# Two transformer layers with attention, gated attention and routed expert mixtures

A Trainium2 kernel in Tile, and a series of changes to it. Each change is traced through the code, then its result is given.

The first layer runs 64 attention steps in a software pipeline inside `tc.manual_schedule`, which keeps the PE, DVE, Activation and Pool queues in the order of the code. PSUM is split by tag into eight banks, `{"s": 2, "t": 2, "o": 1, "mm": 3}`, and an `mm` slot comes free only when the last read of its tile has been done. Within that loop the `routed` and `prepare` generators normalise and rank tokens, `places0` turns the ranks into row numbers, and `scatter0` writes token rows to `x_rows` by indirect DMA. The second phase runs the first layer's experts over 39 tiles of 256 rows, and the third runs the second layer's gated attention and 32 experts over eight groups of 512 tokens. Data dependences between engines are tracked by the framework, which generates the semaphore waits.

## The inputs

The reference program's inputs, by name, type and shape:

~~~text
L0_attn_x: float32 [16, 256, 128]
L0_attn_ln_g: float32 [128]
L0_attn_ln_b: float32 [128]
L0_attn_w_qkv: float32 [1024, 128]
L0_attn_w_out: float32 [128, 512]
L0_ffn_router_w: float32 [128, 8]
L0_ffn_router_b: float32 [8]
L0_ffn_sw1: float32 [128, 256]
L0_ffn_sb1: float32 [256]
L0_ffn_sw2: float32 [256, 128]
L0_ffn_sb2: float32 [128]
L0_ffn_rw1: float32 [8, 128, 256]
L0_ffn_rb1: float32 [8, 256]
L0_ffn_rw2: float32 [8, 256, 128]
L0_ffn_rb2: float32 [8, 128]
L1_attn_ln_w: float32 [128]
L1_attn_ln_b: float32 [128]
L1_attn_uv_w: float32 [640, 128]
L1_attn_uv_b: float32 [640]
L1_attn_gamma: float32 [2, 128]
L1_attn_beta: float32 [2, 128]
L1_attn_w: float32 [127]
L1_attn_o_w: float32 [128, 256]
L1_attn_o_b: float32 [128]
L1_ffn_gate_w: float32 [32, 128]
L1_ffn_gate_bias: float32 [32]
L1_ffn_expert_gate: float32 [32, 64, 128]
L1_ffn_expert_up: float32 [32, 64, 128]
L1_ffn_expert_down: float32 [32, 128, 64]
L1_ffn_shared_gate: float32 [128, 128]
L1_ffn_shared_up: float32 [128, 128]
L1_ffn_shared_down: float32 [128, 128]
~~~

## The kernel

This version passes the check below.

~~~python
import math
from contextlib import ExitStack
import numpy as np
import concourse.bass as bass
import concourse.tile as tile
from concourse import mybir
from concourse.masks import make_identity
from concourse._compat import with_exitstack
F32 = mybir.dt.float32
I32 = mybir.dt.int32
U32 = mybir.dt.uint32
AF = mybir.ActivationFunctionType
ALU = mybir.AluOpType
AX = mybir.AxisListType
PSUM = bass.MemoryType.PSUM
P = 128
B, N, D = 16, 256, 128
T = B * N
G = 512
NG = T // G
NC = G // P
HEADS, DH = 8, 64
E0, H0 = 8, 256
E1, I1 = 32, 64
NGRP = 4
GE = E1 // NGRP
RT = 256
NT0 = 2 * T // RT + E0 - 1
W0 = 2 * H0 + 2
EPS = 1e-5
NEG = -3.4028234663852886e38
TAKEN = -(2.0 ** 127)
ROUTED = 2.5
VEC = {}
for _n, _k in (("ln_g", 1), ("ln_b", 1), ("sb1", 2), ("sb2", 1), ("ln_w1", 1), ("ln_b1", 1),
               ("ub", 2), ("bb", 1), ("bsb", 1), ("g", 2), ("gs", 2), ("be", 2), ("bes", 2), ("ob", 1)):
    VEC[_n] = (sum(k for _, k in VEC.values()), _k)
NVEC = sum(k for _, k in VEC.values())
@with_exitstack
def two_layers(ctx: ExitStack, tc: tile.TileContext, a: dict, out: bass.AP):
    nc = tc.nc
    x_d = a["x"]
    const = ctx.enter_context(tc.tile_pool(name="const", bufs=1))
    keep = ctx.enter_context(tc.tile_pool(name="keep", bufs=NG))
    small = ctx.enter_context(tc.tile_pool(name="small", bufs=4))
    ps = ctx.enter_context(tc.tile_pool(name="ps", bufs=1, space=PSUM))
    rows = ctx.enter_context(tc.tile_pool(name="rows", bufs=2, space=bass.MemoryType.DRAM))
    banks = {"s": 2, "t": 2, "o": 1, "mm": 3}
    turn = [["mm"], 0]
    def bank(tag, name):
        return ps.tile([P, G], F32, tag=tag, name=name, bufs=banks[tag])
    def mm_tile(name):
        tags, n = turn
        turn[1] += 1
        return bank(tags[n % len(tags)], name)
    def acc_tile(name):
        return bank("t", name)
    def load(name, shape, src=None, eng=None, pool=const):
        t = pool.tile(shape, F32, tag=name, name=name)
        (eng or nc.scalar).dma_start(out=t, in_=a[name] if src is None else src)
        return t
    xs = []
    for g in range(NG):
        xg = const.tile([P, NC, D], F32, tag=f"x{g}", name=f"x{g}")
        xs.append(xg)
    x_r = x_d.rearrange("(g c p) d -> g p c d", p=P, c=NC)
    nc.sync.dma_start(out=xs[0], in_=x_r[0])
    vec = load("vec", [P, NVEC])
    first = ExitStack()
    w_a = first.enter_context(tc.tile_pool(name="w_a", bufs=1))
    wv = load("wv", [P, 512], pool=w_a)
    wqk = load("wqk", [P, 512], pool=w_a)
    wqks = load("wqks", [P, 512], pool=w_a)
    cosq = load("cosq", [P, N], pool=w_a, eng=nc.sync)
    sinq = load("sinq", [P, N], pool=w_a, eng=nc.sync)
    cosk = load("cosk", [P, N], pool=w_a, eng=nc.sync)
    sink = load("sink", [P, N], pool=w_a, eng=nc.sync)
    mask = load("mask", [P, 2, N], pool=w_a, eng=nc.sync)
    wo = load("wo", [P, 4, D], pool=w_a)
    rtw = load("rtw", [P, E0])
    rtb = load("rtb", [P, NC, E0], src=a["rtb"].partition_broadcast(P))
    tie0 = load("tie0", [P, E0 * E0], src=a["tie0"].partition_broadcast(P))
    for g in range(1, NG):
        nc.sync.dma_start(out=xs[g], in_=x_r[g])
    upper = load("upper", [P, P])
    steps = load("steps", [P, T // RT], src=a["steps"].partition_broadcast(P))
    tiles = load("tiles", [P, NT0], src=a["tiles"].partition_broadcast(P))
    sw1 = load("sw1", [P, H0])
    sw2 = load("sw2", [P, 2, D])
    rb2 = load("rb2", [E0, D])
    gtw = load("gtw", [P, E1])
    gtb = load("gtb", [P, NC, E1], src=a["gtb"].partition_broadcast(P))
    tieg = load("tieg", [P, NGRP * NGRP], src=a["tieg"].partition_broadcast(P))
    def col(name, i=0):
        at = VEC[name][0] + i
        return vec[:, at : at + 1]
    ident = const.tile([P, P], F32, tag="ident", name="ident")
    make_identity(nc, ident)
    mhalf = const.tile([P, NC], F32, tag="mhalf", name="mhalf")
    nc.gpsimd.memset(mhalf, -0.5)
    ones = const.tile([P, P], F32, tag="ones", name="ones")
    nc.gpsimd.memset(ones, 1.0)
    xn_all = w_a.tile([P, NG * NC, D], F32, tag="xn_all", name="xn_all")
    r2_all = const.tile([P, NG, NC], F32, tag="r2_all", name="r2_all")
    rk_all = const.tile([P, NG * NC, E0], F32, tag="rk_all", name="rk_all")
    pr_all = const.tile([P, NG * NC, E0], F32, tag="pr_all", name="pr_all")
    w0_all = const.tile([P, NG * NC, E0], F32, tag="w0_all", name="w0_all")
    slot_w = const.tile([P, 2, NG * NC], F32, tag="slot_w", name="slot_w")
    slot_at = const.tile([P, 2, NG * NC], U32, tag="slot_at", name="slot_at")
    tile_off = const.tile([P, NT0], I32, tag="tile_off", name="tile_off")
    x_rows = rows.tile([NT0 * RT, D], F32, tag="x_rows", name="x_rows", bufs=1)
    y_rows = rows.tile([NT0 * RT, D], F32, tag="y_rows", name="y_rows", bufs=1)
    def normalise(dst, src, name):
        st = small.tile([P, NC, 6], F32, tag="bst", name=f"bst_{name}")
        mv = small.tile([P, NC, 2], F32, tag="bmv", name=f"bmv_{name}")
        for c in range(NC):
            nc.vector.bn_stats(out=st[:, c, :], in_=src[:, c, :])
        for c in range(NC):
            nc.vector.bn_aggr(out=mv[:, c, :], in_=st[:, c, :])
        ve = small.tile([P, NC], F32, tag="bve", name=f"bve_{name}")
        nc.vector.tensor_scalar(ve, mv[:, :, 1], EPS, None, ALU.add)
        rs = small.tile([P, NC], F32, tag="brs", name=f"brs_{name}")
        nc.gpsimd.tensor_tensor(rs, ve, mhalf, ALU.pow)
        for c in range(NC):
            nc.vector.tensor_scalar(
                dst[:, c, :], src[:, c, :], mv[:, c, 0:1], rs[:, c : c + 1], ALU.subtract, ALU.mult
            )
        return mv[:, :, 1], rs
    def again(r2, var, rs, name):
        ve = small.tile([P, NC], F32, tag="bve2", name=f"bve2_{name}")
        nc.vector.tensor_tensor(ve, rs, rs, ALU.mult)
        nc.vector.tensor_tensor(ve, ve, var, ALU.mult)
        nc.vector.tensor_scalar(ve, ve, EPS, None, ALU.add)
        nc.gpsimd.tensor_tensor(r2, ve, mhalf, ALU.pow)
    def scaled(dst, src, r2):
        for c in range(NC):
            nc.vector.tensor_scalar(dst[:, c, :], src[:, c, :], r2[:, c : c + 1], None, ALU.mult)
    def transposed(src, name):
        t = mm_tile(name)
        for c in range(NC):
            nc.tensor.transpose(t[:, c * P : (c + 1) * P], src[:, c, :], ident)
        return t
    def weights_transposed(w, n, pool, name):
        t = mm_tile(f"{name}_ps")
        for c in range(NC):
            nc.tensor.transpose(t[:n, c * P : (c + 1) * P], w[:, c, :], ident)
        s = pool.tile([n, G], F32, tag=name, name=name)
        nc.vector.tensor_copy(s, t[:n, :])
        return s
    def stored(wT, n, name):
        d = rows.tile([n, G], F32, tag=f"rows{n}", name=f"rows_{name}")
        nc.sync.dma_start(out=d, in_=wT)
        return d
    def before(rank, v, tie, n, name):
        v_o = v.unsqueeze(2).to_broadcast([P, NC, n, n])
        v_i = v.unsqueeze(3).to_broadcast([P, NC, n, n])
        gt = small.tile([P, NC, n, n], F32, tag=f"gt{n}", name=f"gt_{name}", bufs=2)
        eq = small.tile([P, NC, n, n], F32, tag=f"eq{n}", name=f"eq_{name}", bufs=2)
        nc.vector.tensor_tensor(gt, v_o, v_i, ALU.is_gt)
        nc.vector.tensor_tensor(eq, v_o, v_i, ALU.is_equal)
        nc.vector.tensor_tensor(
            eq.rearrange("p c i j -> p c (i j)"),
            eq.rearrange("p c i j -> p c (i j)"),
            tie.unsqueeze(1).to_broadcast([P, NC, n * n]),
            ALU.mult,
        )
        nc.vector.tensor_tensor(gt, gt, eq, ALU.add)
        nc.vector.tensor_reduce(rank, gt, AX.X, ALU.add)
    def route0(g, xnT):
        ps_r = mm_tile(f"rt_{g}")
        ps_r = ps_r[:, : NC * E0].rearrange("p (c e) -> p c e", e=E0)
        for c in range(NC):
            nc.tensor.matmul(ps_r[:, c, :], xnT[:, c * P : (c + 1) * P], rtw, start=True, stop=True)
        yield
        lg = small.tile([P, NC, E0], F32, tag="lg", name=f"lg_{g}")
        nc.vector.tensor_tensor(lg, ps_r, rtb, ALU.add)
        mx = small.tile([P, NC], F32, tag="rmx", name=f"rmx_{g}")
        nc.vector.tensor_reduce(mx, lg, AX.X, ALU.max)
        nc.vector.tensor_tensor(lg, lg, mx.unsqueeze(2).to_broadcast([P, NC, E0]), ALU.subtract)
        pr = pr_all[:, g * NC : (g + 1) * NC, :]
        nc.scalar.activation(pr, lg, AF.Exp)
        yield
        sm = small.tile([P, NC], F32, tag="rsm", name=f"rsm_{g}")
        nc.vector.tensor_reduce(sm, pr, AX.X, ALU.add)
        nc.vector.reciprocal(sm, sm)
        nc.vector.tensor_tensor(pr, pr, sm.unsqueeze(2).to_broadcast([P, NC, E0]), ALU.mult)
        before(rk_all[:, g * NC : (g + 1) * NC, :], pr, tie0, E0, f"r0_{g}")
        yield
    scattered = []
    def places0(wk):
        nch = NG * NC
        fl = lambda t: t.rearrange("p n e -> p (n e)")
        top, sel = (wk.tile([P, nch, E0], F32, tag=f"m{i}", name=f"m{i}", bufs=1) for i in range(2))
        nc.vector.tensor_scalar(fl(sel), fl(rk_all), 2.0, None, ALU.is_lt)
        nc.vector.tensor_scalar(fl(top), fl(rk_all), 0.0, None, ALU.is_equal)
        nc.vector.tensor_tensor(fl(w0_all), fl(sel), fl(pr_all), ALU.mult)
        acc = sel
        for i in range(5):
            k = 1 << i
            nxt = wk.tile([P, nch, E0], F32, tag=f"cum{i % 2}", name=f"cum{i}", bufs=1)
            nc.vector.tensor_copy(nxt[:, :k, :], acc[:, :k, :])
            nc.vector.tensor_tensor(nxt[:, k:, :], acc[:, k:, :], acc[:, : nch - k, :], ALU.add)
            acc = nxt
        ex = wk.tile([P, nch, E0], F32, tag="ex", name="ex", bufs=1)
        nc.vector.tensor_tensor(ex, acc, sel, ALU.subtract)
        pos_ps = mm_tile("pos_ps")[:, : nch * E0]
        nc.tensor.matmul(pos_ps, upper, fl(sel), start=True, stop=False)
        nc.tensor.matmul(pos_ps, ones, fl(ex), start=False, stop=True)
        cnt = mm_tile("cnt_ps")[:, :E0]
        nc.tensor.matmul(cnt, ones, acc[:, nch - 1, :], start=True, stop=True)
        ns = T // RT
        full = wk.tile([P, E0, ns], F32, tag="full", name="full", bufs=1)
        nc.vector.tensor_tensor(
            full, cnt.unsqueeze(2).to_broadcast([P, E0, ns]), steps.unsqueeze(1).to_broadcast([P, E0, ns]), ALU.is_gt
        )
        used = wk.tile([P, E0], F32, tag="used", name="used", bufs=1)
        nc.vector.tensor_reduce(used, full, AX.X, ALU.add)
        low = wk.tile([P, E0, E0], F32, tag="low", name="low", bufs=1)
        nc.vector.tensor_tensor(
            low, used.unsqueeze(1).to_broadcast([P, E0, E0]), tie0.rearrange("p (i j) -> p i j", j=E0), ALU.mult
        )
        begin = wk.tile([P, E0], F32, tag="begin", name="begin", bufs=1)
        nc.vector.tensor_reduce(begin, low, AX.X, ALU.add)
        row0 = wk.tile([P, E0], F32, tag="row0", name="row0", bufs=1)
        nc.vector.tensor_scalar(row0, begin, float(RT), None, ALU.mult)
        pos = wk.tile([P, nch, E0], F32, tag="pos", name="pos", bufs=1)
        nc.vector.tensor_tensor(
            pos, pos_ps.rearrange("p (n e) -> p n e", e=E0), row0.unsqueeze(1).to_broadcast([P, nch, E0]), ALU.add
        )
        nc.vector.tensor_tensor(fl(sel), fl(sel), fl(top), ALU.subtract)
        for s, m in enumerate((top, sel)):
            at = wk.tile([P, nch, E0], F32, tag="at", name=f"at{s}", bufs=1)
            nc.vector.tensor_tensor(at, m, pos, ALU.mult)
            atr = wk.tile([P, nch], F32, tag="atr", name=f"atr{s}", bufs=1)
            nc.vector.tensor_reduce(atr, at, AX.X, ALU.add)
            nc.vector.tensor_copy(slot_at[:, s, :], atr)
        for s, m in enumerate((top, sel)):
            nc.vector.tensor_tensor(m, m, pr_all, ALU.mult)
            nc.vector.tensor_reduce(slot_w[:, s, :], m, AX.X, ALU.add)
        le = wk.tile([P, NT0, E0], F32, tag="le", name="le", bufs=1)
        nc.vector.tensor_tensor(
            le, begin.unsqueeze(1).to_broadcast([P, NT0, E0]), tiles.unsqueeze(2).to_broadcast([P, NT0, E0]), ALU.is_le
        )
        ex_t = wk.tile([P, NT0], F32, tag="ex_t", name="ex_t", bufs=1)
        nc.vector.tensor_reduce(ex_t, le, AX.X, ALU.add)
        nc.vector.tensor_scalar(ex_t, ex_t, -1.0, None, ALU.add)
        off = wk.tile([P, NT0], F32, tag="off", name="off", bufs=1)
        nc.vector.tensor_scalar(off, ex_t, float(P), None, ALU.mult)
        nc.vector.tensor_copy(tile_off, off)
    def scatter0(n):
        for s in range(2):
            ins = nc.gpsimd.indirect_dma_start(
                out=x_rows, out_offset=bass.IndirectOffsetOnAxis(ap=slot_at[:, s, n : n + 1], axis=0),
                in_=xn_all[:, n, :], in_offset=None, bounds_check=NT0 * RT - 1, oob_is_err=True,
            )
            if scattered:
                tc.declare_no_dep(ins.ins, group="places", reason="no two of them write the same row")
            tc.add_to_no_dep_group("places", ins.ins)
            scattered.append(ins)
    yTs, xnTs = [], []
    with first as pa:
        wk = pa.enter_context(tc.tile_pool(name="wkA", bufs=2))
        def routed(g):
            xn = xn_all[:, g * NC : (g + 1) * NC, :]
            again(r2_all[:, g, :], *normalise(xn, xs[g], f"a{g}"), f"b{g}")
            yield
            t = transposed(xn, f"xnT_{g}")
            xnT = keep.tile([P, G], F32, tag="xnT", name=f"xnTs_{g}")
            nc.scalar.copy(xnT, t)
            xnTs.append(xnT)
            yield
            yield from route0(g, xnT)
        xhTs0, vs, oTs, heads = {}, {}, {}, {}
        def prepare(g):
            xh = wk.tile([P, NC, D], F32, tag="xh", name=f"xh_{g}")
            scaled(xh, xn_all[:, g * NC : (g + 1) * NC, :], r2_all[:, g, :])
            yield
            t = transposed(xh, f"xhT_{g}")
            xhT = wk.tile([P, G], F32, tag="xhT", name=f"xhTs_{g}")
            nc.scalar.activation(xhT, t, AF.Identity, bias=col("ln_b"), scale=col("ln_g"))
            xhTs0[g] = xhT
            vs[g] = wk.tile([P, NC, 512], F32, tag="v", name=f"v_{g}")
            yield
        def values(g, c):
            pv = mm_tile(f"pv_{g}_{c}")
            nc.tensor.matmul(pv, xhTs0[g][:, c * P : (c + 1) * P], wv, start=True, stop=True)
            later.append(lambda: nc.scalar.copy(vs[g][:, c, :], pv))
        def over(t):
            return t.unsqueeze(1).to_broadcast([P, 2, N])
        later, turning = [], []
        def rotated(n):
            g, hp = divmod(n, 4)
            h = slice(hp * P, (hp + 1) * P)
            pq = mm_tile(f"pq_{g}_{hp}")
            nc.tensor.matmul(pq, wqk[:, h], xhTs0[g], start=True, stop=True)
            pw = mm_tile(f"pw_{g}_{hp}")
            nc.tensor.matmul(pw, wqks[:, h], xhTs0[g], start=True, stop=True)
            heads[n] = got = []
            def half(what, cs, sn):
                r = wk.tile([P, 2, N], F32, tag=f"rot{what}", name=f"{what}_{g}_{hp}", bufs=3)
                s = wk.tile([P, 2, N], F32, tag="rots", name=f"s{what}_{g}_{hp}", bufs=3)
                nc.vector.tensor_tensor(r, pq.rearrange("p (b n) -> p b n", n=N), over(cs), ALU.mult)
                nc.vector.tensor_tensor(s, pw.rearrange("p (b n) -> p b n", n=N), over(sn), ALU.mult)
                nc.gpsimd.tensor_tensor(r, r, s, ALU.add)
                got.append(r)
            turning.extend((lambda: half("q", cosq, sinq), lambda: half("k", cosk, sink)))
        def scores(s):
            q, k = heads[s // 2]
            b = s % 2
            pr = wk.tile([P, 2, 2, N], F32, tag="pr", name=f"p_{s}", bufs=3)
            mx = small.tile([P, 4], F32, tag="amx", name=f"mx_{s}")
            nm = small.tile([P, 4], F32, tag="anm", name=f"nm_{s}")
            sp = [bank("s", f"s_{s}_{h}").rearrange("p (i j) -> p i j", j=N) for h in range(2)]
            for i in range(2):
                for h in range(2):
                    rows = slice(h * DH, (h + 1) * DH)
                    nc.tensor.matmul(
                        sp[h][:, i, :], q[rows, b, i * P : (i + 1) * P], k[rows, b, :], start=True, stop=True
                    )
            for h in range(2):
                for i in range(2):
                    nc.vector.tensor_tensor_reduce(
                        out=pr[:, h, i, :], in0=sp[h][:, i, :], in1=mask[:, i, :], scale=1.0, scalar=NEG,
                        op0=ALU.add, op1=ALU.max, accum_out=mx[:, 2 * h + i : 2 * h + i + 1],
                    )
                nc.vector.tensor_scalar(nm[:, 2 * h : 2 * h + 2], mx[:, 2 * h : 2 * h + 2], -1.0, None, ALU.mult)
            return pr, nm
        def exponentials(s, pr, nm):
            sm = small.tile([P, 4], F32, tag="asm", name=f"sm_{s}")
            for n in range(4):
                row = pr[:, n // 2, n % 2, :]
                nc.scalar.activation(
                    row, row, AF.Exp, bias=nm[:, n : n + 1], scale=1.0, accum_out=sm[:, n : n + 1]
                )
            return sm
        def divided(s, pr, sm):
            nc.vector.reciprocal(sm, sm)
            for n in range(4):
                row = pr[:, n // 2, n % 2, :]
                nc.vector.tensor_scalar(row, row, sm[:, n : n + 1], None, ALU.mult)
        def turned0(s, pr):
            tps = []
            for h in range(2):
                tp = bank("t", f"t_{s}_{h}")
                for j in range(2):
                    for i in range(2):
                        at = j * N + i * P
                        nc.tensor.transpose(tp[:, at : at + P], pr[:, h, i, j * P : (j + 1) * P], ident)
                tps.append(tp)
            return tps
        def evicted(s, tps):
            pT = wk.tile([P, 2, 2, N], F32, tag="pT", name=f"pT_{s}")
            for h in range(2):
                nc.scalar.copy(pT[:, h].rearrange("p j i -> p (j i)"), tps[h])
            return pT
        def attended(s, pT):
            g, (hp, b) = s // 8, divmod(s % 8, 2)
            if s % 8 == 0:
                oTs[g] = wk.tile([P, 4, G], F32, tag="oT", name=f"oT_{g}")
            op = bank("o", f"o_{s}")[:, :N]
            for j in range(2):
                for h in range(2):
                    nc.tensor.matmul(
                        op[h * DH : (h + 1) * DH, :],
                        vs[g][:, 2 * b + j, (2 * hp + h) * DH : (2 * hp + h + 1) * DH],
                        pT[:, h, j, :], start=(j == 0), stop=(j == 1),
                    )
            nc.scalar.copy(oTs[g][:, hp, b * N : (b + 1) * N], op)
        def project(g):
            oT = oTs.pop(g)
            yp = mm_tile(f"y0_{g}")
            for hp in range(4):
                nc.tensor.matmul(yp, wo[:, hp, :], oT[:, hp, :], start=(hp == 0), stop=(hp == 3))
            yT = keep.tile([P, G], F32, tag="yT", name=f"yT_{g}")
            nc.scalar.activation(yT, yp, AF.Identity, bias=col("sb2"))
            yTs.append(yT)
        NS = NG * 8
        sc, pTs, sms = {}, {}, {}
        order = mybir.EngineType
        with tc.manual_schedule(engines={order.PE, order.DVE, order.Activation, order.Pool}):
            routing = {g: routed(g) for g in range(NG)}
            preparing = {g: prepare(g) for g in range(NG)}
            def step(gens, g, n=1):
                if 0 <= g < NG:
                    for _ in range(n):
                        next(gens[g], None)
            step(routing, 0)
            step(preparing, 0, 2)
            rotated(0)
            for f in turning:
                f()
            turning.clear()
            step(routing, 0, 2)
            step(routing, 1)
            step(preparing, 1)
            for c in range(NC):
                values(0, c)
            for f in later:
                f()
            later.clear()
            step(routing, 0, 2)
            step(routing, 1)
            rotated(1)
            for s in range(-2, NS + 1):
                g, r = divmod(s, 8)
                if 0 <= s < NS:
                    tps = turned0(s, sc.pop(s)[0])
                if 0 <= s + 1 < NS:
                    sms[s + 1] = exponentials(s + 1, *sc[s + 1])
                if 0 <= s < NS:
                    pTs[s] = evicted(s, tps)
                for f in later:
                    f()
                later.clear()
                if turning:
                    turning.pop(0)()
                if s + 2 < NS:
                    sc[s + 2] = scores(s + 2)
                if s >= 1:
                    attended(s - 1, pTs.pop(s - 1))
                if turning:
                    turning.pop(0)()
                if 0 <= s + 1 < NS:
                    divided(s + 1, sc[s + 1][0], sms.pop(s + 1))
                if s % 2 and 2 <= (s + 5) // 2 < NS // 2:
                    rotated((s + 5) // 2)
                if s < 0:
                    step(routing, 1, 2)
                    continue
                if r == 0:
                    step(preparing, g + 1)
                if r == 2 and g:
                    project(g - 1)
                if r in (4, 6) and g + 1 < NG:
                    values(g + 1, r - 4)
                    values(g + 1, r - 3)
                if r == 6:
                    step(preparing, g + 2)
                step(routing, 2 * g + 2 + r // 4, (1, 1, 1, 2)[r % 4])
                if s == 10:
                    zero = w_a.tile([P, 2 * D], F32, tag="zero", name="zero")
                    nc.gpsimd.memset(zero, 0.0)
                    x_r0 = x_rows.rearrange("(t p c) d -> p t (c d)", p=P, c=2)
                    nc.sync.dma_start(out=x_r0, in_=zero.unsqueeze(1).to_broadcast([P, NT0, 2 * D]))
                if s == 26:
                    places0(wk)
                if 27 <= s < 59:
                    scatter0(s - 27)
            project(NG - 1)
    turn[0] = ["mm", "s", "mm", "o", "mm", "s"]
    late = ctx.enter_context(tc.tile_pool(name="late", bufs=1))
    spread = ctx.enter_context(tc.tile_pool(name="spread", bufs=4))
    uvu = load("uvu", [P, 256], pool=late, eng=nc.sync)
    uvv = load("uvv", [P, 256], pool=late, eng=nc.sync)
    uvb = load("uvb", [P, P], pool=late, eng=nc.sync)
    uvs = load("uvs", [P, P], pool=late, eng=nc.sync)
    vb = load("vb", [P, 256], src=a["vb"].partition_broadcast(P), pool=late, eng=nc.sync)
    cosr = load("cosr", [P, N], pool=late, eng=nc.sync)
    sinr = load("sinr", [P, N], pool=late, eng=nc.sync)
    biasT = load("biasT", [P, 2, N], pool=late, eng=nc.sync)
    ow = load("ow", [P, 2, D], pool=late, eng=nc.sync)
    sg = load("sg", [P, P], pool=late, eng=nc.sync)
    su = load("su", [P, P], pool=late, eng=nc.sync)
    sd = load("sd", [P, D], pool=late, eng=nc.sync)
    with ExitStack() as pb:
        wk = pb.enter_context(tc.tile_pool(name="wkB", bufs=2))
        def shared0(g):
            wT = weights_transposed(w0_all[:, g * NC : (g + 1) * NC], E0, wk, "wT0")
            yp = acc_tile(f"y1_{g}")
            nc.tensor.matmul(yp, rb2, wT, start=True, stop=False)
            for c in range(2):
                hp = mm_tile(f"hs_{g}_{c}")
                nc.tensor.matmul(hp, sw1[:, c * P : (c + 1) * P], xnTs[g], start=True, stop=True)
                h = wk.tile([P, G], F32, tag="hs", name=f"hss_{g}_{c}", bufs=4)
                nc.scalar.activation(h, hp, AF.Gelu, bias=col("sb1", c))
                nc.tensor.matmul(yp, sw2[:, c, :], h, start=False, stop=(c == 1))
            nc.vector.tensor_tensor(yTs[g], yTs[g], yp, ALU.add)
        xr = x_rows.rearrange("(t c p) d -> t p c d", p=P, c=2)
        yr = y_rows.rearrange("(t c p) d -> t p c d", p=P, c=2)
        offs = {}
        def fetched(t):
            if t % 8 == 0:
                n = min(8, NT0 - t)
                got = nc.values_load_multi_w_load_instructions(
                    tile_off[0:1, t : t + n], engines=[mybir.EngineType.SP], min_val=0, max_val=(E0 - 1) * P,
                    skip_runtime_bounds_check_because="a count of comparisons, from 0 to 7, times 128",
                )[1]
                for i in range(n):
                    offs[t + i] = got[i]
            we = wk.tile([P, W0], F32, tag="we", name=f"we_{t}", bufs=6)
            nc.sync.dma_start(out=we, in_=a["ex0"][bass.ds(offs[t], P), :])
            xt = wk.tile([P, 2, D], F32, tag="xt", name=f"xt_{t}", bufs=6)
            ins = nc.sync.dma_start(out=xt, in_=xr[t])
            for sc in scattered:
                tc.add_manual_dep(
                    ins.ins, sc.ins.name, mybir.DependencyInfo(mybir.DependencyClass.Sync, mybir.DependencyReason.DATA),
                    reason="rows from all tokens",
                )
            return we, xt
        def turned(t, we, xt):
            tp = mm_tile(f"xtT_{t}")[:, :RT]
            for c in range(2):
                nc.tensor.transpose(tp[:, c * P : (c + 1) * P], xt[:, c, :], ident)
            xT = wk.tile([P, RT], F32, tag="xT", name=f"xT_{t}", bufs=4)
            nc.vector.tensor_copy(xT, tp)
            return we, xT
        def hidden(t, we, xT):
            hp = mm_tile(f"h0_{t}").rearrange("p (c t) -> p c t", t=RT)
            h = wk.tile([P, 2, RT], F32, tag="h", name=f"h0s_{t}", bufs=4)
            for c in range(2):
                nc.tensor.matmul(hp[:, c, :], we[:, c * P : (c + 1) * P], xT, start=True, stop=True)
            for c in range(2):
                at = 2 * H0 + c
                nc.scalar.activation(h[:, c, :], hp[:, c, :], AF.Gelu, bias=we[:, at : at + 1])
            return we, h
        def down(t, we, h):
            yp = mm_tile(f"yr_{t}")[:, : 2 * D].rearrange("p (c d) -> p c d", d=D)
            for ch in range(2):
                for c in range(2):
                    nc.tensor.matmul(
                        yp[:, ch, :], h[:, c, ch * P : (ch + 1) * P], we[:, H0 + c * D : H0 + (c + 1) * D],
                        start=(c == 0), stop=(c == 1),
                    )
            y = wk.tile([P, 2, D], F32, tag="yt", name=f"yt_{t}", bufs=4)
            nc.vector.tensor_copy(y, yp)
            nc.sync.dma_start(out=yr[t], in_=y)
        for g in range(NG):
            shared0(g)
        stage = [fetched, turned, hidden, down]
        at = [0, 4, 5, 6]
        state = {}
        for t in range(NT0 + at[-1]):
            for f, d in zip(stage, at):
                i = t - d
                if 0 <= i < NT0:
                    state[i] = f(i, *state.get(i, ()))
        eg = load("eg", [P, E1 // 2, P], pool=late, eng=nc.sync)
        eu = load("eu", [P, E1 // 2, P], pool=late, eng=nc.sync)
        ed = load("ed", [P, E1 // 2, D], pool=late, eng=nc.sync)
    with ExitStack() as pc:
        wk = pc.enter_context(tc.tile_pool(name="wkC", bufs=2))
        xn1Ts, xhTs, scs = {}, {}, {}
        def finish0(g):
            yg = wk.tile([P, NC * 2, D], F32, tag="yg", name=f"yg_{g}", bufs=1)
            for c in range(NC):
                for s in range(2):
                    nc.gpsimd.indirect_dma_start(
                        out=yg[:, 2 * c + s, :], out_offset=None, in_=y_rows,
                        in_offset=bass.IndirectOffsetOnAxis(
                            ap=slot_at[:, s, g * NC + c : g * NC + c + 1], axis=0
                        ),
                        bounds_check=NT0 * RT - 1, oob_is_err=True,
                    )
            yield
            t = transposed(yTs[g].rearrange("p (c t) -> p c t", t=P), f"yt_{g}")
            nc.vector.tensor_tensor(xs[g], xs[g], t.rearrange("p (c d) -> p c d", d=D), ALU.add)
            for c in range(NC):
                for s in range(2):
                    nc.vector.scalar_tensor_tensor(
                        xs[g][:, c, :], yg[:, 2 * c + s, :], slot_w[:, s, g * NC + c : g * NC + c + 1],
                        xs[g][:, c, :], ALU.mult, ALU.add,
                    )
            yield
            xn = wk.tile([P, NC, D], F32, tag="xn", name=f"xn1_{g}")
            r2 = small.tile([P, NC], F32, tag="brs2", name=f"brs2_{g}")
            again(r2, *normalise(xn, xs[g], f"c{g}"), f"d{g}")
            nc.gpsimd.tensor_tensor(xs[g], xs[g], xn, ALU.add)
            t = transposed(xn, f"xn1T_{g}")
            xnT = wk.tile([P, G], F32, tag="xn1T", name=f"xn1Ts_{g}")
            nc.scalar.copy(xnT, t)
            xn1Ts[g] = xnT
            yield
            xh = wk.tile([P, NC, D], F32, tag="xh", name=f"xh1_{g}")
            scaled(xh, xn, r2)
            t = transposed(xh, f"xh1T_{g}")
            xhT = wk.tile([P, G], F32, tag="xh1T", name=f"xh1Ts_{g}")
            nc.scalar.activation(xhT, t, AF.Identity, bias=col("ln_b1"), scale=col("ln_w1"))
            xhTs[g] = xhT
            yield
            gl = mm_tile(f"gl_{g}")
            for c in range(NC):
                nc.tensor.matmul(
                    gl[:, c * E1 : (c + 1) * E1], xnT[:, c * P : (c + 1) * P], gtw, start=True, stop=True
                )
            sc = wk.tile([P, NC, E1], F32, tag="sc", name=f"sc_{g}")
            nc.scalar.activation(sc.rearrange("p c e -> p (c e)"), gl[:, : NC * E1], AF.Sigmoid)
            scs[g] = sc
            yield
        def route1(g):
            sc = scs[g]
            ch = small.tile([P, NC, E1], F32, tag="ch", name=f"ch_{g}")
            nc.vector.tensor_tensor(ch, sc, gtb, ALU.add)
            t8 = small.tile([P, NC * NGRP, 8], F32, tag="t8", name=f"t8_{g}")
            chg = ch.rearrange("p c (q e) -> p (c q) e", e=GE)
            for n in range(NC * NGRP):
                nc.vector.max(out=t8[:, n, :], in_=chg[:, n, :])
            gs = small.tile([P, NC, NGRP], F32, tag="gsum", name=f"gs_{g}")
            nc.vector.tensor_tensor(gs.rearrange("p c q -> p (c q)"), t8[:, :, 0], t8[:, :, 1], ALU.add)
            rk = small.tile([P, NC, NGRP], F32, tag="grk", name=f"grk_{g}")
            before(rk, gs, tieg, NGRP, f"r1_{g}")
            nc.vector.tensor_scalar(rk, rk, 2.0, None, ALU.is_lt)
            nc.vector.tensor_tensor(
                chg, chg, rk.rearrange("p c q -> p (c q)").unsqueeze(2).to_broadcast([P, NC * NGRP, GE]), ALU.mult
            )
            nc.vector.tensor_scalar(ch, ch, 0.0, None, ALU.add)
            m8 = small.tile([P, NC, 8], F32, tag="m8", name=f"m8_{g}")
            rp = small.tile([P, NC, E1], F32, tag="rp", name=f"rp_{g}")
            for c in range(NC):
                nc.vector.max(out=m8[:, c, :], in_=ch[:, c, :])
            for c in range(NC):
                nc.vector.match_replace(
                    out=rp[:, c, :], in_to_replace=m8[:, c, :], in_values=ch[:, c, :], imm_value=TAKEN
                )
            w = small.tile([P, NC, E1], F32, tag="w1", name=f"w1_{g}")
            nc.vector.scalar_tensor_tensor(w, rp, TAKEN, sc, ALU.is_equal, ALU.mult)
            sm = small.tile([P, NC], F32, tag="wsm", name=f"wsm_{g}")
            nc.vector.tensor_reduce(sm, w, AX.X, ALU.add)
            nc.vector.tensor_scalar(sm, sm, 1e-20, None, ALU.add)
            nc.vector.reciprocal(sm, sm)
            nc.vector.tensor_tensor(w, w, sm.unsqueeze(2).to_broadcast([P, NC, E1]), ALU.mult)
            nc.vector.tensor_scalar(w, w, ROUTED, None, ALU.mult)
            d = stored(weights_transposed(w, E1, wk, "wT1"), E1, f"r1_{g}")
            got = []
            pairs = d.rearrange("(n two) t -> two n t", two=2)
            for q in range(E1 // 4):
                bc = spread.tile([P, 2, G], F32, tag="bc", name=f"bc1_{g}_{q}")
                for h in range(2):
                    nc.sync.dma_start(
                        out=bc[h * I1 : (h + 1) * I1],
                        in_=pairs[h, 2 * q : 2 * q + 2, :].partition_broadcast(I1),
                    )
                got.append(bc)
            return got
        def gau(g, zp):
            xhT = xhTs[g]
            u = wk.tile([P, 2, G], F32, tag="u", name=f"u_{g}", bufs=1)
            base = []
            for what, w, b in (("b", uvb, col("bb")), ("s", uvs, col("bsb"))):
                pb_ = mm_tile(f"pb{what}_{g}")
                nc.tensor.matmul(pb_, w, xhT, start=True, stop=True)
                t = wk.tile([P, G], F32, tag=f"base{what}", name=f"base{what}_{g}", bufs=1)
                nc.scalar.activation(t, pb_, AF.Silu, bias=b)
                base.append(t)
            v = wk.tile([P, NC, 256], F32, tag="v1", name=f"v1_{g}")
            for c2 in range(NC // 2):
                pv = mm_tile(f"pv1_{g}_{c2}").rearrange("p (c e) -> p c e", e=256)
                for c in range(2):
                    at = (2 * c2 + c) * P
                    nc.tensor.matmul(pv[:, c, :], xhT[:, at : at + P], uvv, start=True, stop=True)
                vv = v[:, 2 * c2 : 2 * c2 + 2, :]
                nc.vector.tensor_tensor(vv, pv, vb.unsqueeze(1).to_broadcast([P, 2, 256]), ALU.add)
                nc.scalar.activation(vv, vv, AF.Silu)
            for e in range(2):
                pu = mm_tile(f"pu_{g}_{e}")
                nc.tensor.matmul(pu, uvu[:, e * P : (e + 1) * P], xhT, start=True, stop=True)
                nc.scalar.activation(u[:, e, :], pu, AF.Silu, bias=col("ub", e))
            qk = []
            for n in range(2):
                r = wk.tile([P, 2, N], F32, tag=f"r1{n}", name=f"r1{n}_{g}")
                s = wk.tile([P, 2, N], F32, tag="r1s", name=f"r1s{n}_{g}")
                rf, sf = (t.rearrange("p b n -> p (b n)") for t in (r, s))
                nc.vector.tensor_scalar(rf, base[0], col("g", n), col("be", n), ALU.mult, ALU.add)
                nc.vector.tensor_scalar(sf, base[1], col("gs", n), col("bes", n), ALU.mult, ALU.add)
                nc.vector.tensor_tensor(r, r, cosr.unsqueeze(1).to_broadcast([P, 2, N]), ALU.mult)
                nc.gpsimd.tensor_tensor(s, s, sinr.unsqueeze(1).to_broadcast([P, 2, N]), ALU.mult)
                nc.gpsimd.tensor_tensor(r, r, s, ALU.add)
                qk.append(r)
            q, k = qk
            gated = wk.tile([P, 2, G], F32, tag="gated", name=f"gated_{g}")
            yield
            kerns = []
            for b in range(2):
                sp = mm_tile(f"s1_{g}_{b}")
                for j in range(2):
                    nc.tensor.matmul(
                        sp[:, j * N : (j + 1) * N], k[:, b, j * P : (j + 1) * P], q[:, b, :], start=True, stop=True
                    )
                kn = wk.tile([P, 2, N], F32, tag="kn", name=f"kn_{g}_{b}")
                kf = kn.rearrange("p j i -> p (j i)")
                nc.vector.scalar_tensor_tensor(
                    kf, sp, 1.0 / math.sqrt(128.0), biasT.rearrange("p j i -> p (j i)"), ALU.mult, ALU.add
                )
                nc.vector.scalar_tensor_tensor(kf, kf, 0.0, kf, ALU.max, ALU.mult)
                kerns.append(kn)
            yield
            for b in range(2):
                op = mm_tile(f"o1_{g}_{b}").rearrange("p (e i) -> p e i", i=N)
                for e in range(2):
                    for j in range(2):
                        nc.tensor.matmul(
                            op[:, e, :], v[:, 2 * b + j, e * P : (e + 1) * P], kerns[b][:, j, :],
                            start=(j == 0), stop=(j == 1),
                        )
                at = slice(b * N, (b + 1) * N)
                nc.vector.tensor_tensor(gated[:, :, at], op, u[:, :, at], ALU.mult)
            yield
            for e in range(2):
                nc.tensor.matmul(zp, ow[:, e, :], gated[:, e, :], start=False, stop=False)
            yield
        def finish1(g, zp):
            z = wk.tile([P, G], F32, tag="z", name=f"z_{g}", bufs=1)
            nc.scalar.activation(z, zp, AF.Identity, bias=col("ob"))
            t = transposed(z.rearrange("p (c t) -> p c t", t=P), f"zt_{g}")
            o = wk.tile([P, NC, D], F32, tag="o", name=f"out_{g}")
            nc.vector.tensor_tensor(o, xs[g], t.rearrange("p (c d) -> p c d", d=D), ALU.add)
            nc.sync.dma_start(out=out.rearrange("(g c p) d -> g p c d", p=P, c=NC)[g], in_=o)
        last = None
        for _ in finish0(0):
            pass
        wT = None
        for g in range(NG):
            xnT = xn1Ts[g]
            zp = acc_tile(f"z_{g}")
            queue = []
            attention = gau(g, zp)
            if g == 0:
                wT = route1(0)
                next(attention)
                next(attention)
            wT_next = None
            coming = finish0(g + 1) if g + 1 < NG else None
            for n in range(-1, E1 // 2):
                wg, wu, wd = (sg, su, sd) if n < 0 else (eg[:, n, :], eu[:, n, :], ed[:, n, :])
                gp = mm_tile(f"g1_{g}_{n}")
                nc.tensor.matmul(gp, wg, xnT, start=True, stop=True)
                up = mm_tile(f"u1_{g}_{n}")
                nc.tensor.matmul(up, wu, xnT, start=True, stop=True)
                h = wk.tile([P, G], F32, tag="h1", name=f"h1_{g}_{n}", bufs=4)
                nc.scalar.activation(h, gp, AF.Silu)
                nc.vector.tensor_tensor(h, h, up, ALU.mult)
                if n >= 0:
                    nc.vector.tensor_tensor(h, h, wT[n // 2][:, n % 2, :], ALU.mult)
                queue.append((wd, h))
                if len(queue) > 2:
                    w, r = queue.pop(0)
                    nc.tensor.matmul(zp, w, r, start=(n == 1), stop=False)
                if n == 0 and last is not None:
                    finish1(*last)
                if n in (2, 5, 8, 11) and not (g == 0 and n < 8):
                    next(attention)
                if n in (-1, 3, 4, 6, 7) and coming is not None:
                    next(coming)
                if n == 9 and g + 1 < NG:
                    wT_next = route1(g + 1)
            for w, r in queue:
                nc.tensor.matmul(zp, w, r, start=False, stop=(r is queue[-1][1]))
            wT = wT_next
            last = (g, zp)
        finish1(*last)
def _tables():
    f = np.float32
    c = {}
    inv = (f(1.0) / (10000.0 ** (np.arange(0, DH, 2) / DH)).astype(f)).astype(f)
    t = np.arange(3 * P, dtype=f)
    ang = (t[:, None] * inv[None, :]).astype(f).astype(np.float64)
    sbase = (np.arange(0, DH, 2) + 0.4 * DH) / (1.4 * DH)
    scale = sbase[None, :] ** ((t[:, None] - 192.0) / 64.0)
    def rows(m):
        return np.ascontiguousarray(np.tile(m.T, (4, 1)).astype(f))
    sign = np.repeat([-1.0, 1.0, -1.0, 1.0], 32)[:, None].astype(f)
    q, k = slice(P, 3 * P), slice(0, 2 * P)
    c["cosq"] = rows(np.cos(ang[q]) * scale[q] * DH ** -0.5)
    c["sinq"] = rows(np.sin(ang[q]) * scale[q] * DH ** -0.5) * sign
    c["cosk"] = rows(np.cos(ang[k]) / scale[k])
    c["sink"] = rows(np.sin(ang[k]) / scale[k]) * sign
    i, j = np.arange(N)[:, None], np.arange(N)[None, :]
    m = np.where(np.abs(i - j) > P, f(NEG), f(0)).astype(f)
    c["mask"] = m.reshape(2, P, N).transpose(1, 0, 2)
    inv = (10000.0 ** (np.arange(64) / 64)).astype(f)
    ang = (np.arange(N, dtype=f)[:, None] * inv[None, :]).astype(f).astype(np.float64)
    c["cosr"] = np.tile(np.cos(ang).T, (2, 1)).astype(f)
    c["sinr"] = np.concatenate([-np.sin(ang).T, np.sin(ang).T]).astype(f)
    c["upper"] = np.triu(np.ones((P, P), f), 1)
    c["steps"], c["tiles"] = np.arange(T // RT, dtype=f) * RT, np.arange(NT0, dtype=f)
    for name, n in (("tie0", E0), ("tieg", NGRP)):
        c[name] = np.tril(np.ones((n, n), f), -1).reshape(-1)
    return {n: np.ascontiguousarray(v, dtype=f) for n, v in c.items()}
def _laid_out(v):
    d = {}
    d["x"] = v["L0_attn_x"].reshape(T, D)
    qk, vv = v["L0_attn_w_qkv"][:512], v["L0_attn_w_qkv"][512:]
    d["wqk"] = qk.T
    d["wqks"] = qk.reshape(HEADS, 2, 32, D)[:, ::-1].reshape(512, D).T
    d["wv"] = vv.T
    d["wo"] = v["L0_attn_w_out"].T.reshape(4, P, D).transpose(1, 0, 2)
    d["rtw"] = v["L0_ffn_router_w"]
    d["rtb"] = np.tile(v["L0_ffn_router_b"], (NC, 1))
    d["sw1"] = v["L0_ffn_sw1"]
    d["sw2"] = v["L0_ffn_sw2"].reshape(2, P, D).transpose(1, 0, 2)
    d["ex0"] = np.concatenate([
        v["L0_ffn_rw1"], v["L0_ffn_rw2"].reshape(E0, 2, P, D).transpose(0, 2, 1, 3).reshape(E0, P, H0),
        v["L0_ffn_rb1"].reshape(E0, 2, P).transpose(0, 2, 1)], axis=2).reshape(E0 * P, W0)
    d["rb2"] = v["L0_ffn_rb2"]
    uw, ub = v["L1_attn_uv_w"], v["L1_attn_uv_b"]
    def swap(m):
        return np.concatenate([m[64:], m[:64]])
    d["uvu"], d["uvv"] = uw[:256].T, uw[256:512].T
    d["uvb"], d["uvs"] = uw[512:].T, swap(uw[512:]).T
    d["vb"] = ub[256:512]
    w = v["L1_attn_w"]
    diagonals = np.concatenate([np.repeat(w[:1], 65), w, w, np.repeat(w[126:], 192)])
    toeplitz = np.lib.stride_tricks.sliding_window_view(diagonals[::-1], N)[::-1]
    d["biasT"] = toeplitz.reshape(2, P, N).transpose(1, 0, 2)
    d["ow"] = v["L1_attn_o_w"].T.reshape(2, P, D).transpose(1, 0, 2)
    d["gtw"] = v["L1_ffn_gate_w"].T
    d["gtb"] = np.tile(v["L1_ffn_gate_bias"], (NC, 1))
    for n, src in (("eg", "expert_gate"), ("eu", "expert_up")):
        d[n] = v["L1_ffn_" + src].reshape(E1 // 2, P, D).transpose(2, 0, 1)
    d["ed"] = v["L1_ffn_expert_down"].reshape(E1 // 2, 2, D, I1).transpose(1, 3, 0, 2).reshape(P, E1 // 2, D)
    d["sg"], d["su"] = v["L1_ffn_shared_gate"].T, v["L1_ffn_shared_up"].T
    d["sd"] = v["L1_ffn_shared_down"].T
    ga, be = v["L1_attn_gamma"], v["L1_attn_beta"]
    cols = {
        "ln_g": v["L0_attn_ln_g"], "ln_b": v["L0_attn_ln_b"], "sb1": v["L0_ffn_sb1"].reshape(2, P),
        "sb2": v["L0_ffn_sb2"], "ln_w1": v["L1_attn_ln_w"],
        "ln_b1": v["L1_attn_ln_b"], "ub": ub[:256].reshape(2, P), "bb": ub[512:], "bsb": swap(ub[512:]),
        "g": ga, "gs": np.stack([swap(r) for r in ga]), "be": be, "bes": np.stack([swap(r) for r in be]),
        "ob": v["L1_attn_o_b"],
    }
    d["vec"] = np.concatenate([cols[n].reshape(-1, P) for n in VEC]).T
    return {n: np.ascontiguousarray(m) for n, m in d.items()}
def kernel(**inputs):
    import concourse.bacc as _bacc
    from concourse.bass_utils import run_bass_kernel_spmd as _run
    arrays = {**_laid_out({n: np.asarray(m) for n, m in inputs.items()}), **_tables()}
    nc = _bacc.Bacc("TRN2", target_bir_lowering=False, num_devices=1)
    given, args = {}, {}
    for name, m in arrays.items():
        given[f"in_{name}_dram"] = m
        args[name] = nc.dram_tensor(f"in_{name}_dram", m.shape, mybir.dt.from_np(m.dtype), kind="ExternalInput").ap()
    got = nc.dram_tensor("out_0_dram", (T, D), F32, kind="ExternalOutput").ap()
    with tile.TileContext(nc) as tc:
        two_layers(tc, args, got)
    r = _run(nc, [given], core_ids=[0])
    return r.results[0]["out_0_dram"].reshape(B, N, D)
~~~

## The check

Each version is built for the chip and then run in the instruction-level simulator with its race detector on. The run must end, and the outputs must be finite and agree with the reference within bounds. A version can fail by a data race (a PSUM bank conflict among them), a semaphore race, a deadlock, NaN or inf, wrong values, a read of memory that it has not written, or a refusal by the build. The simulator fills memory that was never written with NaN and refuses most reads of bytes that still belong to an earlier tile. Tile gives a tile its slot at its first write; tiles of one tag take their slots in the order in which the code first writes them, while other ready work may be reordered; a deadlock over slots is found when the kernel is built.

## Change 1, to the kernel above

~~~diff
--- before.py
+++ after.py
@@ -194,6 +194,7 @@
         nc.vector.tensor_scalar(fl(sel), fl(rk_all), 2.0, None, ALU.is_lt)
         nc.vector.tensor_scalar(fl(top), fl(rk_all), 0.0, None, ALU.is_equal)
         nc.vector.tensor_tensor(fl(w0_all), fl(sel), fl(pr_all), ALU.mult)
+        yield
         acc = sel
         for i in range(5):
             k = 1 << i
@@ -201,6 +202,8 @@
             nc.vector.tensor_copy(nxt[:, :k, :], acc[:, :k, :])
             nc.vector.tensor_tensor(nxt[:, k:, :], acc[:, k:, :], acc[:, : nch - k, :], ALU.add)
             acc = nxt
+            if i == 2:
+                yield
         ex = wk.tile([P, nch, E0], F32, tag="ex", name="ex", bufs=1)
         nc.vector.tensor_tensor(ex, acc, sel, ALU.subtract)
         pos_ps = mm_tile("pos_ps")[:, : nch * E0]
@@ -208,6 +211,7 @@
         nc.tensor.matmul(pos_ps, ones, fl(ex), start=False, stop=True)
         cnt = mm_tile("cnt_ps")[:, :E0]
         nc.tensor.matmul(cnt, ones, acc[:, nch - 1, :], start=True, stop=True)
+        yield
         ns = T // RT
         full = wk.tile([P, E0, ns], F32, tag="full", name="full", bufs=1)
         nc.vector.tensor_tensor(
@@ -227,6 +231,7 @@
         nc.vector.tensor_tensor(
             pos, pos_ps.rearrange("p (n e) -> p n e", e=E0), row0.unsqueeze(1).to_broadcast([P, nch, E0]), ALU.add
         )
+        yield
         nc.vector.tensor_tensor(fl(sel), fl(sel), fl(top), ALU.subtract)
         for s, m in enumerate((top, sel)):
             at = wk.tile([P, nch, E0], F32, tag="at", name=f"at{s}", bufs=1)
@@ -234,9 +239,11 @@
             atr = wk.tile([P, nch], F32, tag="atr", name=f"atr{s}", bufs=1)
             nc.vector.tensor_reduce(atr, at, AX.X, ALU.add)
             nc.vector.tensor_copy(slot_at[:, s, :], atr)
+        yield
         for s, m in enumerate((top, sel)):
             nc.vector.tensor_tensor(m, m, pr_all, ALU.mult)
             nc.vector.tensor_reduce(slot_w[:, s, :], m, AX.X, ALU.add)
+        yield
         le = wk.tile([P, NT0, E0], F32, tag="le", name="le", bufs=1)
         nc.vector.tensor_tensor(
             le, begin.unsqueeze(1).to_broadcast([P, NT0, E0]), tiles.unsqueeze(2).to_broadcast([P, NT0, E0]), ALU.is_le
@@ -247,6 +254,7 @@
         off = wk.tile([P, NT0], F32, tag="off", name="off", bufs=1)
         nc.vector.tensor_scalar(off, ex_t, float(P), None, ALU.mult)
         nc.vector.tensor_copy(tile_off, off)
+        yield
     def scatter0(n):
         for s in range(2):
             ins = nc.gpsimd.indirect_dma_start(
@@ -296,14 +304,16 @@
             pw = mm_tile(f"pw_{g}_{hp}")
             nc.tensor.matmul(pw, wqks[:, h], xhTs0[g], start=True, stop=True)
             heads[n] = got = []
-            def half(what, cs, sn):
+            def half(what, cs, sn, eng):
                 r = wk.tile([P, 2, N], F32, tag=f"rot{what}", name=f"{what}_{g}_{hp}", bufs=3)
                 s = wk.tile([P, 2, N], F32, tag="rots", name=f"s{what}_{g}_{hp}", bufs=3)
                 nc.vector.tensor_tensor(r, pq.rearrange("p (b n) -> p b n", n=N), over(cs), ALU.mult)
                 nc.vector.tensor_tensor(s, pw.rearrange("p (b n) -> p b n", n=N), over(sn), ALU.mult)
-                nc.gpsimd.tensor_tensor(r, r, s, ALU.add)
+                eng.tensor_tensor(r, r, s, ALU.add)
                 got.append(r)
-            turning.extend((lambda: half("q", cosq, sinq), lambda: half("k", cosk, sink)))
+            turning.extend((
+                lambda: half("q", cosq, sinq, nc.gpsimd), lambda: half("k", cosk, sink, nc.vector)
+            ))
         def scores(s):
             q, k = heads[s // 2]
             b = s % 2
@@ -412,40 +422,45 @@
                 for f in later:
                     f()
                 later.clear()
-                if turning:
-                    turning.pop(0)()
+                for f in turning:
+                    f()
+                turning.clear()
+                if s < 0:
+                    step(routing, 1, 2)
+                else:
+                    if s % 4 == 0:
+                        step(routing, s // 4 + 1)
+                    step(routing, s // 4 + 2)
+                if s == 24:
+                    placing = places0(wk)
+                if 24 <= s < 31:
+                    next(placing)
+                if r == 0:
+                    step(preparing, g + 1)
+                if s >= 0 and r == 6:
+                    step(preparing, g + 2)
+                if 0 <= s + 1 < NS:
+                    divided(s + 1, sc[s + 1][0], sms.pop(s + 1))
                 if s + 2 < NS:
                     sc[s + 2] = scores(s + 2)
                 if s >= 1:
                     attended(s - 1, pTs.pop(s - 1))
-                if turning:
-                    turning.pop(0)()
-                if 0 <= s + 1 < NS:
-                    divided(s + 1, sc[s + 1][0], sms.pop(s + 1))
                 if s % 2 and 2 <= (s + 5) // 2 < NS // 2:
                     rotated((s + 5) // 2)
                 if s < 0:
-                    step(routing, 1, 2)
                     continue
-                if r == 0:
-                    step(preparing, g + 1)
                 if r == 2 and g:
                     project(g - 1)
                 if r in (4, 6) and g + 1 < NG:
                     values(g + 1, r - 4)
                     values(g + 1, r - 3)
-                if r == 6:
-                    step(preparing, g + 2)
-                step(routing, 2 * g + 2 + r // 4, (1, 1, 1, 2)[r % 4])
                 if s == 10:
                     zero = w_a.tile([P, 2 * D], F32, tag="zero", name="zero")
                     nc.gpsimd.memset(zero, 0.0)
                     x_r0 = x_rows.rearrange("(t p c) d -> p t (c d)", p=P, c=2)
                     nc.sync.dma_start(out=x_r0, in_=zero.unsqueeze(1).to_broadcast([P, NT0, 2 * D]))
-                if s == 26:
-                    places0(wk)
-                if 27 <= s < 59:
-                    scatter0(s - 27)
+                if 30 <= s < 62:
+                    scatter0(s - 30)
             project(NG - 1)
     turn[0] = ["mm", "s", "mm", "o", "mm", "s"]
     late = ctx.enter_context(tc.tile_pool(name="late", bufs=1))
@@ -524,8 +539,7 @@
             y = wk.tile([P, 2, D], F32, tag="yt", name=f"yt_{t}", bufs=4)
             nc.vector.tensor_copy(y, yp)
             nc.sync.dma_start(out=yr[t], in_=y)
-        for g in range(NG):
-            shared0(g)
+        shared0(0)
         stage = [fetched, turned, hidden, down]
         at = [0, 4, 5, 6]
         state = {}
@@ -534,6 +548,8 @@
                 i = t - d
                 if 0 <= i < NT0:
                     state[i] = f(i, *state.get(i, ()))
+        for g in range(1, NG):
+            shared0(g)
         eg = load("eg", [P, E1 // 2, P], pool=late, eng=nc.sync)
         eu = load("eu", [P, E1 // 2, P], pool=late, eng=nc.sync)
         ed = load("ed", [P, E1 // 2, D], pool=late, eng=nc.sync)
~~~

This change turns `places0` into a generator stepped once per iteration from `s == 24`, reorders the attention loop's work, moves the `k` half's add to the vector engine, and defers most `shared0` calls. Two things are to be checked: whether `pos_ps` and `cnt_ps`, held across a yield, leave enough `mm` slots for every in-order queue to advance, and whether every group's `rk_all` is written before `places0` reads it.

The third piece runs at `s == 26` and writes `pos_ps` and `cnt_ps`; the fourth, at `s == 27`, reads both on the vector engine. `rotated(15)` was issued at `s == 25`, and `for f in turning:` queues all reads of its `pq` and `pw` at `s == 26` above `next(placing)`, so the slots come free through earlier work. After the piece, `s == 26` is even and skips `rotated`; `r == 2` brings `project(2)`, whose `yp` takes the third slot and is read by the scalar activation in the same call. At `s == 27` `turning` is empty and routing group 8 is out of range, so no `mm` tile precedes the fourth piece. `rotated(16)` follows it. Three slots are enough.

`routed` finishes in five steps. Group 7 takes four at `s == 20` to 23; the fifth, which calls `before`, is `step(routing, s // 4 + 1)` at `s == 24`, above `next(placing)`. Group 0 gets five steps before the loop, group 1 two there and four at `s == -2` and -1. Every rank is written ahead of the read of `fl(rk_all)`.

Verdict: it passes the check.

Result: the version passed the check.

## Change 2, on top of change 1

~~~diff
--- before.py
+++ after.py
@@ -431,9 +431,9 @@
                     if s % 4 == 0:
                         step(routing, s // 4 + 1)
                     step(routing, s // 4 + 2)
-                if s == 24:
+                if s == 25:
                     placing = places0(wk)
-                if 24 <= s < 31:
+                if 25 <= s < 32:
                     next(placing)
                 if r == 0:
                     step(preparing, g + 1)
~~~

This change starts `places0` at `s == 25` instead of 24, so each of its seven pieces runs one iteration later while `scatter0` still begins at `s == 30`. Two things are to be checked: whether `slot_at` is fully written before `scatter0(0)` is issued, and whether the `mm` tiles first written between the matmuls into `pos_ps` and `cnt_ps` and their reads can get slots without waiting on later queued work.

The seven pieces now run at `s == 25` to 31. `nc.vector.tensor_copy(slot_at[:, s, :], atr)` belongs to the fifth piece and runs for both values of its inner `s` at `s == 29`. `scatter0(0)` is issued at `s == 30` and takes `slot_at[:, s, n : n + 1]` as its offsets, a tracked read after write. This place holds.

The third piece falls at `s == 27`, so `pos_ps` and `cnt_ps` take two of the three `mm` slots and are read by the fourth piece at `s == 28`. Since 27 is odd, `rotated(16)` follows in the same iteration. Its `pq` takes the last slot, and the matmul into `pw` stops at the head of the PE queue for want of a fourth.

At `s == 28`, `for f in turning:` stands above `next(placing)`. The vector queue performs the `q` half's multiply of `pq`, then stops at the multiply that reads `pw`. Behind that stand the `k` half's read of `pq`, `full` with its read of `cnt`, and `pos` with its read of `pos_ps`. Every slot's release waits on `pw`, and `pw` waits on a slot.

Verdict: it deadlocks.

Result: the version deadlocked.

~~~text
DeadlockException: Deadlock detected!
Tile pw_4_0_2232 (needed by I-2233, InstMatmult from kernel.py::305) is waiting for a slot of tag 'mm' of pool 'ps' (bufs=3); all of that tag's slots are held by cnt_ps_2202, pos_ps_2199, pq_4_0_2230.
If the tiles on a line above must be live at the same time, raise bufs= for their tag or give some of them another tag.
  line 848, in kernel: with tile.TileContext(nc) as tc:
~~~

## Change 3, to the kernel above

~~~diff
--- before.py
+++ after.py
@@ -442,10 +442,10 @@
                     nc.gpsimd.memset(zero, 0.0)
                     x_r0 = x_rows.rearrange("(t p c) d -> p t (c d)", p=P, c=2)
                     nc.sync.dma_start(out=x_r0, in_=zero.unsqueeze(1).to_broadcast([P, NT0, 2 * D]))
-                if s == 26:
+                if s == 29:
                     places0(wk)
-                if 27 <= s < 59:
-                    scatter0(s - 27)
+                if 30 <= s < 62:
+                    scatter0(s - 30)
             project(NG - 1)
     turn[0] = ["mm", "s", "mm", "o", "mm", "s"]
     late = ctx.enter_context(tc.tile_pool(name="late", bufs=1))
~~~

This change calls the whole of `places0` at `s == 29` instead of 26 and runs the `scatter0` calls from `s == 30` to 61. Two things are to be checked: whether `pos_ps` and `cnt_ps` can take `mm` slots at that point without waiting on reads queued behind `places0`, and whether all 32 `scatter0` calls still fall inside the loop and after `slot_at` is written.

At `s == 29`, an odd step, `rotated((s + 5) // 2)` issues `rotated(17)` earlier in the same iteration than `places0`. Its `pq` and `pw` take two of the three `mm` slots, and `turning.extend` leaves their reads to the two `turning.pop(0)()` calls of `s == 30`. `places0` then writes `pos_ps` into the third slot, and the matmul into `cnt` needs a fourth.

The Trainium skill's page "PSUM — Partial Sum Buffer" states that the vector queue is strict FIFO. On it, `full` reads `cnt` first, the `pos` add reads `pos_ps` after that, and the halves that read `pq` and `pw` come an iteration later. So `full` waits for the `cnt` matmul, that matmul waits for a slot, and the reads that would release all three slots stand behind `full`. The circle is closed.

The scatters themselves are placed well: `30 <= s < 62` gives `n` from 0 to 31, matching 32 chunks, inside a loop that ends at `s == 64`, and `slot_at` is written at `s == 29`. The slots stop the kernel first.

Verdict: it deadlocks.

Result: the version deadlocked.

~~~text
DeadlockException: Deadlock detected!
Tile cnt_ps_2340 (needed by I-2341, InstMatmult from kernel.py::210) is waiting for a slot of tag 'mm' of pool 'ps' (bufs=3); all of that tag's slots are held by pos_ps_2337, pq_4_1_2311, pw_4_1_2313.
If the tiles on a line above must be live at the same time, raise bufs= for their tag or give some of them another tag.
  line 832, in kernel: with tile.TileContext(nc) as tc:
~~~

## Change 4, on top of change 1

~~~diff
--- before.py
+++ after.py
@@ -317,7 +317,7 @@
         def scores(s):
             q, k = heads[s // 2]
             b = s % 2
-            pr = wk.tile([P, 2, 2, N], F32, tag="pr", name=f"p_{s}", bufs=3)
+            pr = wk.tile([P, 2, 2, N], F32, tag="pr", name=f"p_{s}", bufs=4)
             mx = small.tile([P, 4], F32, tag="amx", name=f"mx_{s}")
             nm = small.tile([P, 4], F32, tag="anm", name=f"nm_{s}")
             sp = [bank("s", f"s_{s}_{h}").rearrange("p (i j) -> p i j", j=N) for h in range(2)]
@@ -411,38 +411,37 @@
             step(routing, 0, 2)
             step(routing, 1)
             rotated(1)
-            for s in range(-2, NS + 1):
+            pieces = [(routing, g) for g in range(2, NG) for _ in range(6)]
+            for s in range(-3, NS + 1):
                 g, r = divmod(s, 8)
                 if 0 <= s < NS:
                     tps = turned0(s, sc.pop(s)[0])
-                if 0 <= s + 1 < NS:
-                    sms[s + 1] = exponentials(s + 1, *sc[s + 1])
+                if 0 <= s + 2 < NS:
+                    sms[s + 2] = exponentials(s + 2, *sc[s + 2])
                 if 0 <= s < NS:
                     pTs[s] = evicted(s, tps)
                 for f in later:
                     f()
                 later.clear()
+                if 0 <= s + 1 < NS:
+                    divided(s + 1, sc[s + 1][0], sms.pop(s + 1))
+                if s + 3 < NS:
+                    sc[s + 3] = scores(s + 3)
                 for f in turning:
                     f()
                 turning.clear()
                 if s < 0:
                     step(routing, 1, 2)
-                else:
-                    if s % 4 == 0:
-                        step(routing, s // 4 + 1)
-                    step(routing, s // 4 + 2)
-                if s == 24:
-                    placing = places0(wk)
-                if 24 <= s < 31:
-                    next(placing)
+                elif s < len(pieces):
+                    step(*pieces[s])
                 if r == 0:
                     step(preparing, g + 1)
                 if s >= 0 and r == 6:
                     step(preparing, g + 2)
-                if 0 <= s + 1 < NS:
-                    divided(s + 1, sc[s + 1][0], sms.pop(s + 1))
-                if s + 2 < NS:
-                    sc[s + 2] = scores(s + 2)
+                if s == 38:
+                    placing = places0(wk)
+                if 38 <= s < 45:
+                    next(placing)
                 if s >= 1:
                     attended(s - 1, pTs.pop(s - 1))
                 if s % 2 and 2 <= (s + 5) // 2 < NS // 2:
@@ -459,8 +458,9 @@
                     nc.gpsimd.memset(zero, 0.0)
                     x_r0 = x_rows.rearrange("(t p c) d -> p t (c d)", p=P, c=2)
                     nc.sync.dma_start(out=x_r0, in_=zero.unsqueeze(1).to_broadcast([P, NT0, 2 * D]))
-                if 30 <= s < 62:
-                    scatter0(s - 30)
+                if 44 <= s < 62:
+                    for n in range((s - 44) * 16 // 9, (s - 43) * 16 // 9):
+                        scatter0(n)
             project(NG - 1)
     turn[0] = ["mm", "s", "mm", "o", "mm", "s"]
     late = ctx.enter_context(tc.tile_pool(name="late", bufs=1))
@@ -539,7 +539,8 @@
             y = wk.tile([P, 2, D], F32, tag="yt", name=f"yt_{t}", bufs=4)
             nc.vector.tensor_copy(y, yp)
             nc.sync.dma_start(out=yr[t], in_=y)
-        shared0(0)
+        for g in range(NG):
+            shared0(g)
         stage = [fetched, turned, hidden, down]
         at = [0, 4, 5, 6]
         state = {}
@@ -548,8 +549,6 @@
                 i = t - d
                 if 0 <= i < NT0:
                     state[i] = f(i, *state.get(i, ()))
-        for g in range(1, NG):
-            shared0(g)
         eg = load("eg", [P, E1 // 2, P], pool=late, eng=nc.sync)
         eu = load("eu", [P, E1 // 2, P], pool=late, eng=nc.sync)
         ed = load("ed", [P, E1 // 2, D], pool=late, eng=nc.sync)
~~~

This change computes `scores` three steps ahead with four `pr` buffers, feeds routing from a `pieces` list, moves `places0` and `scatter0` later, and restores all `shared0` calls before the expert loop. Two things are to be checked: whether each `pr` slot is free of its earlier readers when `scores(s + 3)` writes it, and whether `mm` tiles requested while `pos_ps` and `cnt_ps` are live wait only on earlier queued work.

With `bufs=4`, the tile that `scores(s + 3)` writes follows the `pr` of step `s - 1` in its slot. That tile was used by `exponentials` in iteration `s - 3`, by `divided` in `s - 2`, and by the transposes of `turned0` in `s - 1`. All of these stand in earlier iterations, and the transposes' two `t` banks are emptied by `evicted` in its own iteration. The write waits only on work already ahead of it.

The third piece of `places0` runs at `s == 40` and the fourth at `s == 41`. Before the third, `rotated(22)` from `s == 39` has its reads queued by `for f in turning:`, the `pv` copies of `s == 38` went out at `s == 39`, and `step(preparing, g + 1)` writes a tile that the scalar engine reads in the same step. After it, 40 is even and `r == 0`, so neither `rotated`, `project` nor `values` runs. At `s == 41` `turning` is empty, `pieces` ended with `s == 35`, and `rotated(23)` comes after the fourth piece. No other `mm` tile is first written in the code between their matmuls and their reads.

Verdict: it passes the check.

Result: the version passed the check.

## Change 5, on top of change 4

~~~diff
--- before.py
+++ after.py
@@ -438,9 +438,9 @@
                     step(preparing, g + 1)
                 if s >= 0 and r == 6:
                     step(preparing, g + 2)
-                if s == 38:
+                if s == len(pieces):
                     placing = places0(wk)
-                if 38 <= s < 45:
+                if len(pieces) <= s < len(pieces) + 7:
                     next(placing)
                 if s >= 1:
                     attended(s - 1, pTs.pop(s - 1))
~~~

This change starts `places0` at `s == len(pieces)`, which is 36, instead of 38, and steps its seven pieces from there. Two things are to be checked: whether group 7's `rk_all` and `pr_all` are written before the first piece reads them, and whether the `mm` tiles first written between the matmuls into `pos_ps` and `cnt_ps` and their reads get slots without waiting on later queued work.

Group 7 fills entries 30 to 35 of `pieces`, and `step(*pieces[s])` takes one per iteration. `routed` reaches its last yield in five steps, so the step that finishes `pr_all` and calls `before` for `rk_all` is issued at `s == 34`. The first piece of `places0` reads both at `s == 36` through tracked dependences. This place holds.

The third piece falls at `s == 38`, where `pos_ps` and `cnt_ps` take two of three `mm` slots; the fourth reads them at `s == 39`. At `s == 38`, `r == 6`, so `values(g + 1, r - 4)` and `values(g + 1, r - 3)` follow. The first `pv` takes the last slot, and the second's matmul stops at the head of the PE queue.

The first `pv` is copied through `later` at `s == 39`, behind `evicted(39)` on the scalar queue, which needs the transposes of `turned0(39)`. `cnt` and `pos_ps` are read on the vector queue behind the reductions of `scores(42)`, which need its matmuls. Those transposes and matmuls are queued on PE behind the stopped matmul, so no slot is ever released.

Verdict: it deadlocks.

Result: the version deadlocked.

~~~text
DeadlockException: Deadlock detected!
Tile pv_5_3_2864 (needed by I-2865, InstMatmult from kernel.py::294) is waiting for a slot of tag 'mm' of pool 'ps' (bufs=3); all of that tag's slots are held by cnt_ps_2854, pos_ps_2851, pv_5_2_2862.
If the tiles on a line above must be live at the same time, raise bufs= for their tag or give some of them another tag.
  line 847, in kernel: with tile.TileContext(nc) as tc:
~~~

## Change 6, to the kernel above

~~~diff
--- before.py
+++ after.py
@@ -171,7 +171,6 @@
         ps_r = ps_r[:, : NC * E0].rearrange("p (c e) -> p c e", e=E0)
         for c in range(NC):
             nc.tensor.matmul(ps_r[:, c, :], xnT[:, c * P : (c + 1) * P], rtw, start=True, stop=True)
-        yield
         lg = small.tile([P, NC, E0], F32, tag="lg", name=f"lg_{g}")
         nc.vector.tensor_tensor(lg, ps_r, rtb, ALU.add)
         mx = small.tile([P, NC], F32, tag="rmx", name=f"rmx_{g}")
@@ -179,7 +178,6 @@
         nc.vector.tensor_tensor(lg, lg, mx.unsqueeze(2).to_broadcast([P, NC, E0]), ALU.subtract)
         pr = pr_all[:, g * NC : (g + 1) * NC, :]
         nc.scalar.activation(pr, lg, AF.Exp)
-        yield
         sm = small.tile([P, NC], F32, tag="rsm", name=f"rsm_{g}")
         nc.vector.tensor_reduce(sm, pr, AX.X, ALU.add)
         nc.vector.reciprocal(sm, sm)
~~~

This change removes the first two yields of `route0`, so the router matmuls, the softmax and `before` are issued as one piece. Two things are to be checked: whether `ps_r` gets its `mm` slot at the new issue points without waiting on later queued work, and whether the chain through `lg`, `Exp` and `pr_all` on the vector and scalar queues depends only on instructions already ahead of it.

`routed` now yields three times, and its third step issues all of `route0`. In the loop, `(1, 1, 1, 2)[r % 4]` puts that step at `r == 2` or `r == 6`, at even `s`, where no `rotated` runs and both `turning.pop(0)()` calls have already queued the reads of the previous `pq` and `pw`. At `r == 2` `project` holds one slot until its own scalar activation. At `r == 6` two `pv` tiles hold two slots, and `ps_r` takes the third. Group 0's follows the flushed halves of `rotated(0)`, and group 1's, at `s == -2`, those of `rotated(1)`. Each slot is freed by earlier work.

`lg` reads `ps_r` after four matmuls already issued, `Exp` reads `lg`, and `sm` reads `pr`. Ahead of `Exp` the scalar queue holds copies and activations whose inputs come from PE and vector work issued earlier, and `gt` and `eq` are touched only by the vector engine, in order. `lg` now releases `ps_r` within the piece. Group 7 is ranked at `s == 22`, before `places0` at `s == 26`.

Verdict: it passes the check.

Result: the version passed the check.
